# A change to a kernel

A Trainium2 kernel in Tile. Each change is traced through the code before it is run; then its result is given, and at the end why.

## The inputs

From the reference program:

~~~python
kernel_name = 'mk_xattn_ffn_d1_seqx_r2_db2d44'
~~~

The reference program's inputs, by name, type and shape:

~~~text
x: float32 [32, 512, 512]
ctx_1024: float32 [32, 512, 512]
L0_xattn_Wq: float32 [512, 512]
L0_xattn_bq: float32 [512]
L0_xattn_Wk: float32 [512, 512]
L0_xattn_bk: float32 [512]
L0_xattn_Wv: float32 [512, 512]
L0_xattn_bv: float32 [512]
L0_ffn_gate_weight: float32 [8, 512]
L0_ffn_ln_gamma: float32 [512]
L0_ffn_ln_beta: float32 [512]
L0_ffn_wi: float32 [8, 512, 2048]
L0_ffn_wo: float32 [8, 2048, 512]
L0_ffn_conf_w1: float32 [256, 512]
L0_ffn_conf_b1: float32 [256]
L0_ffn_conf_w2: float32 [1, 256]
L0_ffn_conf_b2: float32 [1]
L0_ffn_comp_w: float32 [1, 512]
L0_ffn_comp_b: float32 [1]
~~~

## The kernel

This version passes the check below. Parts that the changes do not touch are left out, as marked.

~~~python
import heapq
from contextlib import ExitStack
import numpy as np
import concourse.bass as bass
import concourse.tile as tile
from concourse import mybir
from concourse._compat import with_exitstack
from concourse.masks import make_identity
F32 = mybir.dt.float32
I32 = mybir.dt.int32
AF = mybir.ActivationFunctionType
ALU = mybir.AluOpType
AX = mybir.AxisListType
P = 128
B, S, D = 32, 512, 512
E, I = 8, 2048
CAP = 1024
TC = S // P
DC = D // P
IC = I // P
EPS = 1e-5
FILTER0 = float(np.exp(4.5j * np.arctan(np.log(1e-10))).real)
UNFILLED = float(1 << 20)
# ... lines 24 to 71 left out
def _bc(ap, shape):
    return ap.to_broadcast(shape)
@with_exitstack
def tile_xattn_ffn(ctx: ExitStack, tc: tile.TileContext, a: dict, gain: float):
# ... lines 76 to 78 left out
    const = ctx.enter_context(tc.tile_pool(name="const", bufs=1))
    dram = ctx.enter_context(tc.tile_pool(name="dram", bufs=1, space=bass.MemoryType.DRAM))
    tokbuf = dram.tile([n_tok, D], F32, name="tokbuf")
    meta = [dram.tile([n_slot, 3], I32, name=f"meta{t}") for t in range(TC)]
    ident = const.tile([P, P], F32, name="ident")
    make_identity(nc, ident)
    gamma = const.tile([P, DC], F32, name="gamma")
    nc.sync.dma_start(gamma, a["gamma"])
    beta = const.tile([P, DC], F32, name="beta")
# ... lines 88 to 90 left out
class Timeline:
    def __init__(self):
        self.heap, self.count = [], 0
    def at(self, t, f, *args):
        heapq.heappush(self.heap, (t, self.count, f, args))
        self.count += 1
    def steps(self, t, dt, gen):
        def step():
            for _ in gen:
                yield dt
        self.at(t, step)
    def run(self):
        while self.heap:
            t, _, f, args = heapq.heappop(self.heap)
            more = f if hasattr(f, "__next__") else f(*args)
            if f is not next and hasattr(more, "__next__"):
                wait = next(more, None)
                if wait is not None:
                    self.at(t + wait, more)
def in_order(tc, first):
    last = {}
    for ins in list(tc.nc.cur_bb.bb.instructions)[first:]:
        prev = last.get(ins.engine)
        if prev is not None:
            tc.add_manual_dep(
                ins, prev,
                mybir.DependencyInfo(mybir.DependencyClass.NoSync, mybir.DependencyReason.DATA),
                reason="planned order",
            )
        last[ins.engine] = ins.name
def rsqrt(nc, pool, x, n, name, most, tag):
    y = pool.tile([P, n], F32, tag=f"rs_y{tag}", bufs=1 + (tag == "n"), name=f"rs_{name}", padded_shape=[P, most])
    bits = pool.tile([P, n], I32, tag=f"rs_i{tag}", bufs=1 + (tag == "n"), name=f"rsi_{name}", padded_shape=[P, most])
# ... lines 124 to 127 left out
    t = pool.tile([P, n], F32, tag=f"rs_t{tag}", bufs=1 + (tag == "n"), name=f"rst_{name}", padded_shape=[P, most])
    for _ in range(3):
# ... lines 130 to 135 left out
def exp(nc, pool, x, n, name, most):
    tile1 = lambda tag, dt: pool.tile([P, n], dt, tag=tag, name=f"{tag}_{name}", padded_shape=[P, most], bufs=1)
# ... lines 138 to 159 left out
def attention_and_routing(tc, a, gain, ident, gamma, beta, tokbuf, meta):
# ... lines 161 to 164 left out
    H = TC // 2
    HS = S // 2
    Q = P // DC
# ... lines 168 to 170 left out
    ROW = 57.5
# ... lines 172 to 174 left out
    with ExitStack() as es:
        pool = lambda name, bufs, **kw: es.enter_context(tc.tile_pool(name=name, bufs=bufs, **kw))
# ... lines 177 to 196 left out
        tt = nc.vector.tensor_tensor
        tok_rows = lambda ap: ap.rearrange("(t p) d -> p t d", p=P)
        rows = lambda ap: ap.rearrange("(c p) n -> p c n", p=P)
        def onward(ap):
            return ap.rearrange("(h w p) d -> w p h d", h=H, p=P)[0]
        def behind(b, ap, h, t, store=False, add=False):
            at_row = bass.IndirectOffsetOnAxis(ap=back[:, b, h : h + 1], axis=0)
            return nc.gpsimd.indirect_dma_start(
                out=ap if store else t,
                out_offset=at_row if store else None,
                in_=t if store else ap,
                in_offset=None if store else at_row,
                bounds_check=n_tok - 1,
                oob_is_err=False,
                **({"compute_op": ALU.add} if add else {}),
            )
        w = [{} for _ in range(B)]
        nmean, vsum, fac, off = (wp.tile([P, B, TC], F32, name=n) for n in ("nmean", "vsum", "fac", "off"))
        wave = wp.tile([P, TC], F32, name="wave")
        fwd = fwdp.tile([P, TC, P], F32, name="fwd")
        fwdq = fwdp.tile([P, 1 + H, 2 * P], F32, name="fwdq")
        inv = wp.tile([P, TC, P], F32, name="inv")
        wt = {n: wtp.tile([P, DC, D], F32, name=f"w{n}") for n in "kvq"}
        bias = wp.tile([P, 3, 2, 2], F32, name="bias")
        signs = wp.tile([P, 4, 1, 2, 2], F32, name="signs")
        plain = {}
        gate = wp.tile([P, DC, Q], F32, name="gate")
        four = wp.tile([P, E], F32, name="four")
        ones = wp.tile([P, P], F32, name="ones")
        tri = [wp.tile([P, P], F32, name=f"tri{way}") for way in range(2)]
        iota8 = wp.tile([P, TC, E], F32, name="iota8")
        iota8m = wp.tile([P, TC, E], F32, name="iota8m")
        entry = wp.tile([P, B, TC, 3], I32, name="entry")
        back = wp.tile([P, B, H], I32, name="back")
        empty = wp.tile([P, E * CAP // P, 3], I32, name="empty")
        before = [None] * (B + 1)
        def load_weight(n):
            p, tag = {"k": (resp, "r"), "v": (resp, "r"), "q": (tokp, "tok")}[n]
            plain[n] = p.tile([P, DC, D], F32, tag=tag, name=f"w{n}_plain")
            nc.sync.dma_start(plain[n], rows(a[f"w{n}"]))
        def turn_weight(n, h, copy):
            copy(
                wt[n][:, :, h * HS : (h + 1) * HS].rearrange("p c (f j) -> p c f j", j=2),
                plain[n].rearrange("p c (j h f) -> p c h f j", j=2, h=2)[:, :, h],
            )
        def offsets():
            plain = nyp.tile([P, 3, 4], F32, tag="nym", name="bias_plain", bufs=1)
            with nc.allow_non_contiguous_dma(reason="one row"):
                for i, n in enumerate("qkv"):
                    nc.scalar.dma_start(plain[:, i], a[f"b{n}"].rearrange("o (g f) -> f (o g)", g=4))
            yield 7.5
            for i, by in enumerate((S * FILTER0, S / gain, S / gain)):
                nc.gpsimd.tensor_scalar(
                    bias[:, i], plain[:, i].rearrange("p (j h) -> p h j", j=2), by, None, ALU.mult
# ... lines 251 to 255 left out
        def small_tables():
# ... lines 257 to 276 left out
            before[0] = sm.tile([P, TC + 1, E], F32, tag="before", name="before_0", bufs=2)
            nc.vector.memset(before[0][:, 0, :], 0.0)
        def load_stats(b):
            p, tag = (tokp, "tokT") if b == 1 else (xsp, "xs")
            w[b]["xs"] = p.tile([P, TC, D], F32, tag=tag, name=f"xs_{b}")
            nc.sync.dma_start(w[b]["xs"], tok_rows(x_in[b]))
        def stats(b, t0, t1):
            def sums(t):
                if t == 0:
                    w[b]["total"] = sm.tile([P, TC], F32, tag="total", name=f"total_{b}")
                x = w[b]["xs"][:, t, :]
                nc.scalar.activation(x, x, AF.Identity, accum_out=w[b]["total"][:, t : t + 1])
            def squares(t):
                x = w[b]["xs"][:, t, :]
                nc.scalar.activation(
                    x, x, AF.Square, bias=nmean[:, b, t : t + 1], accum_out=vsum[:, b, t : t + 1]
                )
# ... lines 294 to 297 left out
        def first_stats(b, t):
            if t == 0:
                w[b]["mx"] = sm.tile([P, TC, 2], F32, tag="mv", name=f"mx_{b}")
            mv = w[b]["mx"]
            st = sm.tile([P, 6], F32, tag="bnst", name=f"bx_{b}_{t}")
            nc.vector.bn_stats(st, w[b]["xs"][:, t, :])
            nc.vector.bn_aggr(mv[:, t, :], st)
            if t == TC - 1:
                nc.vector.tensor_scalar(nmean[:, b, :], mv[:, :, 0], -1.0, None, ALU.mult)
                nc.vector.tensor_scalar(vsum[:, b, :], mv[:, :, 1], float(D), None, ALU.mult)
        def factors(b0, b1):
# ... lines 309 to 311 left out
            tile1 = lambda tag: sm.tile([P, n], F32, tag=tag, name=f"{tag}_{b0}", padded_shape=[P, most], bufs=1)
            v, nm = flat(vsum), flat(nmean)
            arg = sm.tile([P, 2 * n], F32, tag="fa", name=f"fa_{b0}", padded_shape=[P, 2 * most], bufs=1)
# ... lines 315 to 347 left out
        def load_x(b):
            w[b]["x"] = inp.tile([P, TC, D], F32, tag="x", name=f"x_{b}")
            nc.sync.dma_start(w[b]["x"], tok_rows(x_in[b]))
        def load_ctx(b):
            w[b]["ctx"] = c = inp.tile([P, 2, H, D], F32, tag="ctx", name=f"ctx_{b}")
            nc.sync.dma_start(c[:, 0], onward(ctx_in[b]))
            for h in range(H):
                behind(b, flat_rows(ctx_in), h, c[:, 1, h])
        def minus_ctx(b):
            c = w[b]["ctx"][:, 1]
            nc.scalar.activation(c, c, AF.Copy, scale=-1.0)
        def add_ctx(b, i):
            c = w[b]["ctx"]
            nc.gpsimd.dma_start(c[:, i], onward(ctx_in[b]) if i else c[:, 1], accum_op=ALU.add)
        def add_ctx_now(b, i):
            c, to = w[b]["ctx"], w[b]["qs"]
            tt(to[:, i], c[:, 0], c[:, 1], (ALU.add, ALU.subtract)[i])
        def first_fold(j):
            i, k = j % 2, j // 2
            if j == 0:
                w[0]["cs"] = foldp.tile([P, 2, H, D], F32, tag="cs", name="cs_0")
            tt(w[0]["cs"][:, i, k], w[0]["qs"][:, k, 0], w[0]["qs"][:, k, 1], (ALU.add, ALU.subtract)[i])
        def fold_ctx(b, i):
            if i == 0:
                w[b]["cs"] = foldp.tile([P, 2, H, D], F32, tag="cs", name=f"cs_{b}")
            c = w[b]["ctx"]
            tt(w[b]["cs"][:, i], c[:, :, 0], c[:, :, 1], (ALU.add, ALU.subtract)[i])
        def new_qs(b):
            w[b]["qs"] = foldp.tile([P, 2, H, D], F32, tag="qs", name=f"qs_{b}")
        def minus_x(b):
            new_qs(b)
            nc.scalar.activation(w[b]["qs"][:, 1], w[b]["x"][:, H:TC, :], AF.Copy, scale=-1.0)
        def add_x(b, i):
            to = w[b]["x"][:, H:TC, :] if i else w[b]["qs"][:, 1]
            nc.gpsimd.dma_start(to, w[b]["x"][:, 0:H, :], accum_op=ALU.add)
        def add_x_now(b, i):
            if i == 0 and "qs" not in w[b]:
                new_qs(b)
            x = w[b]["x"]
            to = x[:, H:TC, :] if i else w[b]["qs"][:, 1]
            tt(to, x[:, 0:H, :], x[:, H:TC, :], (ALU.subtract, ALU.add)[i])
        def fold_x(b, i):
            x = w[b]["x"]
            tt(w[b]["qs"][:, 0, i, :], x[:, 2, :], x[:, 3, :], (ALU.add, ALU.subtract)[i])
        def signed_x(b, i):
            nc.scalar.activation(w[b]["qs"][:, 0, i, :], w[b]["x"][:, 3, :], AF.Copy, scale=(1.0, -1.0)[i])
        def add_x_quarters(b):
            nc.gpsimd.dma_start(
                w[b]["qs"][:, 0], w[b]["x"][:, 2:3, :].to_broadcast([P, H, D]), accum_op=ALU.add
            )
        def scale(b, t):
            x = w[b]["x"][:, t, :]
            nc.scalar.activation(
                x, x, AF.Identity, bias=off[:, b, t : t + 1], scale=fac[:, b, t : t + 1]
            )
        def forward(b, tag, t, dt):
            def context(ps, dc):
                for i, to in ((0, 0), (2, 3), (1, 1), (3, 2)):
                    nc.tensor.matmul(
                        ps[:, to * P : (to + 1) * P], w[b]["cs"][:, i // 2, i % 2, dc * P : (dc + 1) * P], fwd[:, i, :],
                        start=True, stop=True,
                    )
# ... lines 410 to 422 left out
            def mm(dc):
                if dc == 0:
                    w[b][tag] = fp.tile([P, DC, S], F32, tag=tag, name=f"{tag}_{b}")
                w[b]["ps", tag, dc] = ps = ps_f.tile([P, S], F32, tag="psf", name=f"ps_{tag}_{b}_{dc}")
                (context if tag == "cf" else query)(ps, dc)
# ... lines 428 to 430 left out
        def project(b, n, c, t0, t1, t_blk):
# ... lines 432 to 435 left out
            def mm(ri):
                if ri == 0:
                    w[b][key] = ps_p.tile([P, 2, D], F32, tag="psp", name=f"pp_{n}_{b}_{c}")
                for dc in range(DC):
                    lo = (c * 2 + ri) * P
                    nc.tensor.matmul(
                        w[b][key][:, ri, :], w[b][f][:, dc, lo : lo + P], wt[n][:, dc, :],
                        start=(dc == 0), stop=(dc == DC - 1),
                    )
            def real_rows():
                w[b]["ny", n] = nyp.tile([1, 2, D], F32, tag="ny", name=f"ny_{n}_{b}", bufs=1)
                nc.scalar.copy(w[b]["ny", n], w[b][key][0:1])
            def real_rows_out():
                if "nyid" not in w[b]:
                    w[b]["nyid"] = dr.tile([3, 2 * D], F32, tag="nyid", name=f"nyid_{b}")
                nc.sync.dma_start(w[b]["nyid"][i : i + 1], w[b]["ny", n].rearrange("o l d -> o (l d)"))
            def halves():
                w[b]["xz", n, c] = xzp.tile([P, 2, HS], F32, tag="xz", name=f"xz_{n}_{b}_{c}")
                nc.scalar.copy(w[b]["xz", n, c][:, ::-1, :], w[b][key][:, :, HS:])
            def block(part, op):
                if ("blk", c) not in w[b]:
                    w[b]["blk", c] = blkp.tile(
                        [P, 3, 4, 2 * P], F32, tag=f"blk{c}", name=f"blk{c}_{b}"
                    )
                tt(blk()[:, part], w[b][key][:, :, 0:HS], w[b]["xz", n, c], op)
# ... lines 461 to 469 left out
        def real_lanes(b, t, t_mul, t_out):
            def back_in():
                w[b]["nyi"] = nyp.tile([P, 3, 2, 2, 2], F32, tag="nyi", name=f"nyi_{b}", bufs=1)
                with nc.allow_non_contiguous_dma(reason="two rows"):
                    nc.sync.dma_start(
                        w[b]["nyi"].rearrange("p n l h j -> p (n l) h j"),
                        w[b]["nyid"].rearrange("n (l h f j) -> f (n l) h j", l=2, h=2, j=2),
                    )
            def times(l, r, to, name):
                m = nyp.tile([P, 4, 2, 2, 2], F32, tag="nymm", name=f"nym_{name}_{b}", bufs=1)
# ... lines 480 to 492 left out
            def multiply():
                lane = w[b]["nyi"]
                nc.gpsimd.tensor_tensor(lane[:, :, 0], lane[:, :, 0], bias, ALU.add)
                yield
                yield from times(lane[:, 0], lane[:, 1], lane[:, 0], "qk")
                w[b]["nyo"] = o = nyp.tile([P, 2, 2, 2], F32, tag="nyo", name=f"nyo_{b}", bufs=1)
                yield from times(lane[:, 0], lane[:, 2], o.rearrange("p l j h -> p l h j"), "v")
            def out_again():
                w[b]["nyod"] = dr.tile([P, 8], F32, tag="nyod", name=f"nyod_{b}")
                nc.sync.dma_start(w[b]["nyod"], w[b]["nyo"].rearrange("p l j h -> p (l j h)"))
            def back():
                with nc.allow_non_contiguous_dma(reason="two rows"):
                    marks["row", b] = nc.sync.dma_start(
                        w[b]["y"][0:1, 0].rearrange("o r (g f) -> o (r g) f", f=P),
                        w[b]["nyod"].rearrange("f x -> x f").unsqueeze(0),
                    )
# ... lines 509 to 512 left out
        def matrix_product(b, c, second):
# ... lines 514 to 519 left out
            ab = [
                prodp.tile([P, 2, 2, 4 * n], F32, tag=tag, name=f"{tag}_{name}")
# ... lines 522 to 546 left out
            w[b]["o", c] = o = blkp.tile([P, 4, 2 * n], F32, tag="prod", name=f"o_{name}", bufs=2)
# ... lines 548 to 553 left out
        def components(b, c):
            if c == 0:
                w[b]["y"] = yp.tile([P, 2, 2, D], F32, tag="y", name=f"y_{b}")
            o5 = w[b]["o", c].rearrange("p (r q) (f j) -> p r q j f", r=2, j=2)
            y5 = w[b]["y"][:, c].rearrange("p r (j h f) -> p r j h f", j=2, h=2)
            tt(y5[:, :, :, 0, :], o5[:, :, 0], o5[:, :, 1], ALU.add)
            yield
            tt(y5[:, 0, :, 1, :], o5[:, 1, 0], o5[:, 1, 1], ALU.subtract)
            tt(y5[:, 1, :, 1, :], o5[:, 0, 1], o5[:, 0, 0], ALU.subtract)
            yield
        def inverse(b, c):
            for ri in range(2):
                w[b]["ps", c, ri] = ps = ps_f.tile([P, D], F32, tag="psf", name=f"back_{b}_{c}_{ri}")
                nc.tensor.matmul(ps, inv[:, 2 * c + ri, :], w[b]["y"][:, c, ri, :], start=True, stop=True)
        def sines(b, c):
            if c == 0:
                w[b]["r"] = resp.tile([P, TC, D], F32, tag="r", name=f"r_{b}")
            w[b]["si", c] = si = w[b]["r"][:, 2, :] if c == 0 else w[b]["y"][:, 1, 0, :]
            nc.scalar.copy(si, w[b]["ps", c, 1])
        def part(b, c, i):
            co, si = w[b]["ps", c, 0], w[b]["si", c]
            if c == 0:
                tt(w[b]["r"][:, i, :], co, si, (ALU.add, ALU.subtract)[i])
            else:
                w[b]["odd"] = w[b]["y"][:, 0]
                tt(w[b]["odd"][:, i, :], *((si, co) if i else (co, si)), (ALU.add, ALU.subtract)[i])
        def upper(b):
            tt(w[b]["r"][:, H:TC, :], w[b]["r"][:, 0:H, :], w[b]["odd"], ALU.subtract)
        def lower(b, now=False):
            r = w[b]["r"][:, 0:H, :]
            if now:
                tt(r, r, w[b]["odd"], ALU.add)
            else:
                nc.gpsimd.dma_start(r, w[b]["odd"], accum_op=ALU.add)
        def add_input(b, way):
            r = w[b]["r"]
            if way:
                for h in range(H):
                    behind(b, flat_rows(x_in), h, r[:, 2 * h + 1], add=True)
            else:
                nc.gpsimd.dma_start(r[:, 0::2, :], onward(x_in[b]), accum_op=ALU.add)
        def sums(b):
            if "sum" not in w[b]:
                w[b]["sum"] = sm.tile([P, TC], F32, tag="sum", name=f"sum_{b}")
            return w[b]["sum"]
        def sum_up(b, t):
            r = w[b]["r"][:, t, :]
            nc.scalar.activation(r, r, AF.Identity, accum_out=sums(b)[:, t : t + 1])
        def add_odd(b, t):
            r = w[b]["r"][:, t, :]
            nc.vector.scalar_tensor_tensor(
                r, r, 1.0, w[b]["odd"][:, t % 2, :], ALU.mult, (ALU.add, ALU.subtract)[t // 2],
                accum_out=sums(b)[:, t : t + 1],
            )
        def means(b):
            w[b]["ng"] = sm.tile([P, TC], F32, tag="ng", name=f"ng_{b}")
            nc.scalar.activation(w[b]["ng"], w[b]["sum"], AF.Copy, scale=-1.0 / D)
        def square(b, t):
            if "sq" not in w[b]:
                w[b]["sq"] = sm.tile([P, TC], F32, tag="sq", name=f"sq_{b}")
            if t == 0 and b < B - 1:
                w[b]["tok"] = tokp.tile([P, TC, D], F32, tag="tok", name=f"tok_{b}")
            elif t == 0:
                w[b]["room"] = prodp.tile([P, TC, D], F32, tag="pa", name="room")
            nc.scalar.activation(
                w[b]["tok" if b < B - 1 else "room"][:, t, :], w[b]["r"][:, t, :], AF.Square,
                bias=w[b]["ng"][:, t : t + 1], accum_out=w[b]["sq"][:, t : t + 1],
            )
        def residual(b, t0, t1, t_in):
            for c, t in enumerate((t0, t1)):
                at(t, inverse, b, c)
                at(t + 1.85, sines, b, c)
                at(t + 2.5 + 1.6 * c, part, b, c, 0)
                at(t + 3.1 + 1.6 * c, part, b, c, 1)
            at(t1 + 5.3, upper, b)
            at(t1 + 6.2, lower, b)
            for way in range(2):
                at(t_in + 0.5 * way, add_input, b, way)
        def residual_last(b, t0, t1):
            def twice():
                r = w[b]["r"]
                nc.scalar.copy(r[:, H:TC, :], r[:, 0:H, :])
            for c, t in enumerate((t0, t1)):
                at(t, inverse, b, c)
                at(t + 1.85, sines, b, c)
# ... lines 639 to 646 left out
        def norms(b):
            arg = sm.tile([P, 2, TC], F32, tag="na", name=f"na_{b}")
# ... lines 649 to 656 left out
            w[b]["nm"] = nm = sm.tile([P, 2, TC], F32, tag="nb", name=f"nb_{b}")
            marks["norms"] = tt(nm, r, _bc(w[b]["ng"].unsqueeze(1), [P, 2, TC]), ALU.mult)
            yield
            w[b]["one"] = one = sm.tile([P, TC], F32, tag="n1", name=f"n1_{b}")
            nc.vector.tensor_scalar(one, r[:, 0, :], 1.0, None, ALU.add)
            yield
        def token(b, t):
            if "tok" not in w[b]:
                w[b]["tok"] = tokp.tile([P, TC, D], F32, tag="tok", name=f"tok_{b}")
            nc.scalar.activation(
                w[b]["tok"][:, t, :], w[b]["r"][:, t, :], AF.Identity,
                bias=w[b]["nm"][:, 1, t : t + 1], scale=w[b]["rs"][:, t : t + 1],
            )
        def result(b, t):
            r = w[b]["r"][:, t, :]
            nc.scalar.activation(
                r, r, AF.Identity, bias=w[b]["nm"][:, 0, t : t + 1], scale=w[b]["one"][:, t : t + 1]
            )
        def store_tokens(b):
            marks["tok", b] = nc.sync.dma_start(tok_rows(tokbuf[b * S : (b + 1) * S, :]), w[b]["tok"])
        def store_on(b):
            nc.sync.dma_start(onward(a["out"][b * S : (b + 1) * S, :]), w[b]["r"][:, 0::2, :])
        def store_behind(b, h):
            marks["r", b] = behind(b, a["out"], h, w[b]["r"][:, 2 * h + 1], store=True)
        def transposes(b, dc, ts, psum=None):
            if "tokT" not in w[b]:
                w[b]["tokT"] = tokp.tile([P, DC, S], F32, tag="tokT", name=f"tokT_{b}")
            if ("pt", dc) not in w[b]:
                w[b]["pt", dc] = psum() if psum else ps_t.tile([P, S], F32, tag="pst", name=f"pt_{b}_{dc}")
            for t in ts:
                nc.tensor.transpose(
                    w[b]["pt", dc][:, t * P : (t + 1) * P], w[b]["tok"][:, t, dc * P : (dc + 1) * P], ident
                )
        def turned(b, dc, vector=False):
            to, ps = w[b]["tokT"][:, dc, :], w[b]["pt", dc]
            g, o = gamma[:, dc : dc + 1], beta[:, dc : dc + 1]
            if vector:
                nc.vector.tensor_scalar(to, ps, g, o, ALU.mult, ALU.add)
            else:
                nc.scalar.activation(to, ps, AF.Identity, bias=o, scale=g)
        def logits(b):
            w[b]["lp"] = ps_t.tile([P, S], F32, tag="pst", name=f"lp_{b}")
            for dc in range(DC):
                nc.tensor.matmul(
                    w[b]["lp"][dc * Q : (dc + 1) * Q, :], gate[:, dc, :], w[b]["tokT"][:, dc, :],
                    start=True, stop=True,
                )
        def shares(b):
            w[b]["lps"] = w[b]["tokT"][:, 0, :]
            nc.scalar.copy(w[b]["lps"], w[b]["lp"])
        def add_shares(b):
            w[b]["lg"] = ps_s.tile([P, TC, E], F32, tag="pss", name=f"lg_{b}")
            for t in range(TC):
                nc.tensor.matmul(
                    w[b]["lg"][:, t, :], w[b]["lps"][:, t * P : (t + 1) * P], four, start=True, stop=True
                )
        def choose(b):
            shape = [P, TC, E]
            tile8 = lambda n: sm.tile(shape, F32, tag=n, name=f"{n}_{b}")
            tile1 = lambda n: sm.tile([P, TC], F32, tag=n, name=f"{n}_{b}")
# ... lines 717 to 741 left out
        def ranks(b):
            w[b]["rk"] = rk = ps_s.tile([P, TC, E], F32, tag="pss", name=f"rk_{b}")
            for way in range(2):
                to = rk[:, way::2, :]
                nc.tensor.matmul(to, tri[way], w[b]["hot"][:, way::2, :], start=True, stop=False)
                nc.tensor.matmul(to, ones, before[b][:, way:TC:2, :], start=False, stop=True)
        def weigh(b):
            w[b]["ex"] = ex = sm.tile([P, TC, E], F32, tag="ex", name=f"ex_{b}")
            nc.scalar.activation(ex, w[b]["d"], AF.Exp)
        def place(b):
            den = sm.tile([P, TC], F32, tag="den", name=f"den_{b}")
# ... lines 753 to 759 left out
            rank = sm.tile([P, TC], F32, tag="rank", name=f"rank_{b}")
# ... lines 761 to 766 left out
            w[b]["slot"] = slot = sm.tile([P, TC], I32, tag="slot", name=f"slot_{b}")
            marks["slot"] = tt(slot, top, rank, ALU.add)
            yield
        def count(b):
            if b + 1 < B:
                before[b + 1] = sm.tile([P, TC + 1, E], F32, tag="before", name=f"before_{b + 1}", bufs=2)
                nc.vector.tensor_copy(before[b + 1][:, 0, :], before[b][:, TC, :])
        def scatter(b):
            for t in range(TC):
                nc.gpsimd.indirect_dma_start(
                    out=meta[t],
                    out_offset=bass.IndirectOffsetOnAxis(ap=w[b]["slot"][:, t : t + 1], axis=0),
                    in_=entry[:, b, t, :],
                    in_offset=None,
                    bounds_check=E * CAP - 1,
                    oob_is_err=False,
                )
        pair = {}
        def two(dc):
            if dc % 2 == 0:
                pair[dc // 2] = ps_p.tile([P, 2, S], F32, tag="psp", name=f"pt_pair_{dc // 2}")
            return pair[dc // 2][:, dc % 2, :]
# ... lines 789 to 791 left out
        at(-7.8, load_weight, "k")
        at(-7.7, load_stats, 0)
        at(-7.6, load_stats, 1)
        at(-7.5, load_weight, "v")
        at(-7.4, load_x, 0)
        at(-7.3, offsets)
        at(-7.1, lambda: nc.sync.dma_start(wave, a["wave"]))
        at(-7.0, lambda: nc.sync.dma_start(fwdq, a["fwdq"]))
        at(-6.8, load_weight, "q")
        at(-6.6, small_tables)
        at(3.5, load_ctx, 1)
        at(7.5, load_stats, 2)
        at(24.0, lambda: nc.sync.dma_start(inv, a["inv"]))
        at(24.1, lambda: nc.sync.dma_start(gate[:, :, 0:E], rows(a["gate"])))
        at(29.2, load_x, 1)
        for t in range(TC):
            at(36.0 + 0.1 * t, lambda t=t: nc.sync.dma_start(meta[t].rearrange("(p c) w -> p c w", p=P), empty))
        at(-4.7, new_qs, 0)
        for t, f, *args in (
            (-4.6, add_ctx_now, 0, 0), (-3.5, first_fold, 0), (-2.9, first_fold, 1),
            (-2.3, add_ctx_now, 0, 1), (-1.2, first_fold, 2), (-0.6, first_fold, 3),
            (23.4, minus_ctx, 1), (16.0, add_ctx, 1, 0), (25.0, add_ctx, 1, 1),
            (25.6, add_x_now, 0, 0), (26.7, add_x_now, 0, 1), (27.9, fold_x, 0, 0), (28.5, fold_x, 0, 1),
        ):
            at(t, f, *args)
        for h in range(2):
            at(0.2 + h, turn_weight, "k", h, nc.vector.tensor_copy)
            at(4.2 + 1.3 * h, turn_weight, "v", h, nc.scalar.copy)
            at(15.3 + 1.3 * h, turn_weight, "q", h, nc.scalar.copy)
        for t in range(TC):
            at(22.5 + 0.74 * t, scale, 0, t)
        for b in range(2):
            for t in range(TC):
                at(2.2 + 3.0 * b + 0.75 * t, first_stats, b, t)
        ahead = [(0, 12.6, 19.4), (0, 28.0, 41.1), (0, 59.2, 62.2)]
        ahead += [(b, *t) for b in range(1, B) for t in ((20.4, 26.2), (39.2, 46.8))]
        for b, (row, t0, t1) in zip(range(2, B), ahead):
            stats(b, base[row] + t0, base[row] + t1)
            if b + 1 < B:
                at(base[row] + t1 + 3.0, load_stats, b + 1)
        steps(8.3, 0.21, factors(0, 2))
        steps(44.5, 0.45, factors(2, 4))
        steps(base[2] + 2.0, 0.85, factors(4, 7))
        steps(base[4] + 2.0, 1.7, factors(7, 11))
        steps(base[7] + 2.0, 2.6, factors(11, 17))
        steps(base[12] + 2.0, 3.4, factors(17, 27))
        steps(base[17] + 2.0, 6.0, factors(27, B))
        for b in range(B):
            o = base[b]
            last = b == B - 1
            tx, tn, ta, tf, tl, cf, cl, cn, c0, c1 = {
                0: (36.9, 39.9, 40.1, 49.2, 51.0, 34.6, 37.0, 66.0, 45.0, 67.2),
                1: (27.8, 30.9, 32.0, 40.0, 50.0, 27.5, 30.5, 49.2, 40.0, 53.0),
            }.get(b, (13.2, 17.4, 18.7, 31.0, 40.5, 16.3, 19.4, 41.5, 29.0, 44.5))
            if b + 1 < B:
                for t in range(TC):
                    at(o + tx + 0.74 * t, scale, b + 1, t)
                at(o + tn, minus_x, b + 1)
                if b:
                    at(o + tf + 1.3, add_x_quarters, b + 1)
                for i in range(2):
                    at(o + ta + 0.2 * i, add_x, b + 1, i)
                    at(o + tf + 0.6 * i, signed_x if b else fold_x, b + 1, i)
                    at(o + cf + 1.1 * i, fold_ctx, b + 1, i)
            if b + 2 < B:
                at(o + tl, load_x, b + 2)
                at(o + cl, load_ctx, b + 2)
                at(o + cn, minus_ctx, b + 2)
                at(o + c0, add_ctx, b + 2, 0)
                at(o + c1, add_ctx, b + 2, 1)
            forward(b, "cf", o, 0.875)
            if b == 0:
                times = {"k0": (3.7, 7.15, 12.4), "v0": (10.6, 14.05, 19.3), "k1": (17.5, 20.95, 25.0)}
                times |= {"v1": (24.4, 27.85, 33.0), "q0": (36.6, 40.05, 45.5), "q1": (43.5, 46.95, 51.6)}
                forward(0, "qf", 31.3, 1.31)
            else:
                times = {"k0": (8.75, 12.2, 18.6), "q0": (15.65, 19.1, 24.4), "v0": (24.75, 29.9, 34.6)}
                times |= {"k1": (33.8, 37.7, 42.0), "q1": (41.15, 45.05, 49.6), "v1": (49.5, 53.75, 59.0)}
                forward(b, "qf", o + 3.5, 1.31)
            for n, (t0, t1, tb) in times.items():
                project(b, n[0], int(n[1]), o + t0, o + t1, o + tb)
            if b == 0:
                real_lanes(b, o + 49.0, o + 53.0, o + 60.0)
                pt = 29.2, 51.2, 60.2, 38.2, 61.6, 71.0
            else:
                real_lanes(b, o + 38.9, *((o + 39.5, o + 48.3) if last else (o + 45.0, o + 58.5)))
                if last:
                    pt = 30.6, 40.4, 49.2, 53.0, 62.4, 71.2
                else:
                    pt = 30.6, 41.6, 51.0, 54.4, 64.2, 73.6
            steps(o + pt[0], 1.13, matrix_product(b, 0, False))
            steps(o + pt[1], 1.1, matrix_product(b, 0, True))
            steps(o + pt[2], 0.6, components(b, 0))
            steps(o + pt[3], 1.1, matrix_product(b, 1, False))
            steps(o + pt[4], 1.1, matrix_product(b, 1, True))
            steps(o + pt[5], 0.6, components(b, 1))
            o1, o2 = base[b + 1], base[b + 2]
            if not last:
                residual(b, o1 + 22.6, o1 + 28.2, o1 + 41.0)
                for t in range(TC):
                    at(o1 + 61.7 + 1.31 * t, sum_up, b, t)
                    at(o1 + 66.4 + 0.9 * t, square, b, t)
                at(o1 + 66.35, means, b)
            if b < B - 2:
                for t in range(TC):
                    at(o2 + 26.2 + 0.74 * t, token, b, t)
                    at(o2 + 36.4 + 0.74 * t, result, b, t)
                steps(o2 + 12.5, 0.42, norms(b))
                at(o2 + 30.0, store_tokens, b)
                if b < B - 3:
                    at(o2 + 40.2, store_behind, b, 0)
                    at(o2 + 52.0, store_behind, b, 1)
                    at(o2 + 65.0, store_on, b)
                else:
                    at(o2 + 42.9, store_on, b)
                    at(o2 + 44.5, store_behind, b, 0)
                    at(o2 + 51.0, store_behind, b, 1)
                for dc, (t0, t1) in enumerate(((33.35, 35.5), (37.25, 38.3), (44.6, 45.2), (52.95, 53.6))):
                    at(o2 + t0, transposes, b, dc, range(TC))
                    at(o2 + t1, turned, b, dc)
                lp, sh, lg, ch, cd, ct, rk, we, pl, sc = (
                    (66.25, 70.05, 73.15, 74.0, 0.5, 83.0, 85.65, 89.0, 90.0, 104.5)
                    if b < B - 3
                    else (62.0, 62.9, 63.6, 64.0, 0.25, 67.5, 67.6, 67.2, 68.2, 70.5)
                )
                at(o2 + lp, logits, b)
                at(o2 + sh, shares, b)
                at(o2 + lg, add_shares, b)
                steps(o2 + ch, cd, choose(b))
                at(o2 + ct, count, b)
                at(o2 + rk, ranks, b)
                at(o2 + we, weigh, b)
                steps(o2 + pl, cd, place(b))
                at(o2 + sc, scatter, b)
            elif b == B - 2:
                for t in range(TC):
                    at(end + 15.2 + 0.72 * t, token, b, t)
                    at(end + 25.4 + 0.7 * t, result, b, t)
                steps(end + 12.5, 0.17, norms(b))
                at(end + 17.9, store_tokens, b)
                at(end + 28.3, store_on, b)
                for h in range(H):
                    at(end + 28.3 + (0.1, 1.7)[h], store_behind, b, h)
                for dc in range(DC):
                    other = lambda dc=dc: ps_p.tile([P, 2, S], F32, tag="psp", name=f"pt_{B - 2}_{dc}")[:, 0, :]
                    at(end + 18.0 + 0.9 * dc, transposes, b, dc, range(TC), other if dc % 2 else None)
                    at(end + 18.6 + 0.9 * dc, turned, b, dc)
                at(end + 22.1, logits, b)
                at(end + 22.5, shares, b)
                at(end + 23.2, add_shares, b)
                steps(end + 23.6, 0.17, choose(b))
                at(end + 25.6, ranks, b)
                at(end + 25.7, count, b)
                at(end + 25.3, weigh, b)
                steps(end + 26.0, 0.2, place(b))
                at(end + 27.8, scatter, b)
            else:
                residual_last(b, o + 57.15, end + 15.6)
                for t in range(TC):
                    at(end + 22.3 + 0.72 * t, square, b, t)
                steps(end + 25.1, 0.19, norms(b))
                for t in range(TC):
                    at(end + 28.2 + 0.72 * t, token, b, t)
                    at(end + 40.7 + 0.72 * t, result, b, t)
                    for dc in range(DC):
                        at(end + 31.5 + 0.72 * t, transposes, b, dc, (t,), lambda dc=dc: two(dc))
                at(end + 31.1, store_tokens, b)
                at(end + 43.6, store_on, b)
                for h in range(H):
                    at(end + 43.6 + (0.1, 1.7)[h], store_behind, b, h)
                for dc in range(DC):
                    at(end + 34.5 + 0.7 * (dc // 2), turned, b, dc, dc % 2 == 1)
                at(end + 36.0, logits, b)
                at(end + 37.1, shares, b)
                at(end + 37.8, add_shares, b)
                steps(end + 38.2, 0.22, choose(b))
                at(end + 40.6, ranks, b)
                at(end + 39.7, weigh, b)
                steps(end + 41.6, 0.22, place(b))
                at(end + 43.3, scatter, b)
        plan.run()
        in_order(tc, first)
        return marks
P1, P2, P3, P4, P5, P6, P7 = (0, 0), (1, 2), (6, 3), (3, 6), (4, 4), (5, 5), (2, 1)
def sums_a(nc, s):
    tt = nc.vector.tensor_tensor
    tt(s(4), s(2), s(3), ALU.add)
    tt(s(5), s(4), s(0), ALU.subtract)
    tt(s(6), s(1), s(5), ALU.subtract)
    return tt(s(2), s(0), s(2), ALU.subtract)
def sums_b(nc, s, b12=None):
    tt = nc.vector.tensor_tensor
    b12 = s(1) if b12 is None else b12
    tt(s(4), b12, s(0), ALU.subtract)
    tt(s(5), s(3), s(4), ALU.subtract)
    tt(s(6), s(2), s(5), ALU.subtract)
    tt(s(1), s(3), b12, ALU.subtract)
class Blocks:
    def __init__(self, nc, room, a, b):
        self.nc = nc
        self.a = [a(0, 0), a(0, 1), a(1, 0), a(1, 1)] + [room[:, i] for i in range(3)]
        self.b = [b(0, 0), room[:, 6], b(1, 0), b(1, 1)] + [room[:, i] for i in range(3, 6)]
        sums_a(nc, lambda s: self.a[s])
        sums_b(nc, lambda s: self.b[s], b(0, 1))
    def product(self, psum, temp, name):
        nc, tt = self.nc, self.nc.vector.tensor_tensor
        banks = [psum.tile([P, 4, P], F32, tag="r", name=f"s{i}_{name}") for i in range(2)]
        out = temp.tile([P, 4, P], F32, tag="q", name=f"q_{name}", bufs=1)
        for (x, y), bank, at in (
            (P1, 0, 0), (P2, 0, 1), (P6, 0, 2), (P5, 1, 0), (P7, 1, 1), (P3, 1, 2), (P4, 1, 3)
        ):
            for i in range(4):
                nc.tensor.matmul(
                    banks[bank][:, at], self.a[x][:, i], self.b[y][:, i], start=(i == 0), stop=(i == 3)
                )
        one, two = banks
        both = [P, 2, P]
        nc.scalar.copy(out[:, 2], one[:, 0])
        tt(out[:, 0::3], one[:, 1:3], _bc(out[:, 2:3], both), ALU.add)
        tt(out[:, 1:3], two[:, 0:2], _bc(out[:, 3:4], both), ALU.add)
        tt(out[:, 3], two[:, 0], out[:, 2], ALU.add)
        tt(out[:, 1:3], two[:, 2:4], out[:, 1:3], ALU.add)
        return out.rearrange("p (m d) n -> p m (d n)", m=2)
def block_product(
    nc, psum, temp, name, lhs, rhs, k, out=(None,) * 4, then=(None,) * 4, deep={}, ahead={}
):
    tt = nc.vector.tensor_tensor
    def product(n, which):
        if n in ahead:
            ahead[n]()
        if n in deep:
            return deep[n]()
        to = psum.tile([P, 2, 256], F32, tag="r", name=f"r{n}_{name}")
        a, b = which
        for m in range(2):
            for i in range(k):
                nc.tensor.matmul(to[:, m, :], lhs(a, m, i), rhs(b, i), start=(i == 0), stop=(i == k - 1))
        return to
    tile = lambda tag, **kw: temp.tile([P, 2, 256], F32, tag=tag, name=f"{tag}_{name}", **kw)
    c = list(out)
    def result(i, place, x, y):
        c[i] = place if c[i] is None else c[i]
        tt(c[i], x, y, ALU.add)
        if then[i] is not None:
            then[i]()
    p1, u2, u3 = tile("p1"), tile("u2"), tile("u3", bufs=1)
    nc.scalar.copy(p1, product(1, P1))
    p2 = product(2, P2)
    tt(u2, product(6, P6), p1, ALU.add)
    result(0, p1, p2, p1)
    tt(u3, product(7, P7), u2, ALU.add)
    p5 = product(5, P5)
    tt(u2, p5, u2, ALU.add)
    result(3, tile("u4", bufs=1) if c[3] is None else None, p5, u3)
    result(2, u3, product(4, P4), u3)
    result(1, u2, product(3, P3), u2)
    return c
def experts(tc, a, ident, gamma, beta, tokbuf, meta, marks):
    nc = tc.nc
    after = lambda i: tc.issue_after(getattr(i, "ins", i))
    n_tok = B * S
    SC = CAP // P
    H = min(512, CAP)
    HC = H // P
    G = 4
    N = 256
    with ExitStack() as es:
        pool = lambda name, bufs, **kw: es.enter_context(tc.tile_pool(name=name, bufs=bufs, **kw))
        wip = pool("wip", 1)
        wop = pool("wop", 1)
        hp = pool("hp", 1)
        gp = pool("gp", 5)
        tmp = pool("tmp", 2)
        tp = pool("tp", 1)
        mp = pool("mp", 1)
        ps_r = pool("ps_r", 6, space=bass.MemoryType.PSUM)
        ps_x = pool("ps_x", 2, space=bass.MemoryType.PSUM)
        def load_wi(e, g):
            t = wip.tile([P, 7, 2, N], F32, tag=f"wi{g}", name=f"wi_{e}_{g}")
            for h in range(2):
                cut = a["wi"][e][:, (h * G + g) * N : (h * G + g + 1) * N]
                nc.sync.dma_start(
                    t[:, 2 * h : 2 * h + 2].rearrange("p s k i -> p (s k) i"),
                    cut.rearrange("(c p) i -> p c i", p=P),
                )
            return t
        def sum_wi(t):
            sums_a(nc, lambda s: t[:, s])
            return t
        def load_wo(e):
            t = [wop.tile([P, 2 * G, N], F32, tag=f"wo{s}", name=f"wo_{e}_{s}") for s in range(7)]
            for s in range(4):
                i, d = divmod(s, 2)
                cut = a["wo"][e][i * I // 2 : (i + 1) * I // 2, d * N : (d + 1) * N]
                nc.sync.dma_start(t[s], cut.rearrange("(k p) d -> p k d", p=P))
            return t
        def sum_wo(t):
            for h in range(2):
                sums_b(nc, lambda s: t[s][:, h * G : (h + 1) * G])
            return t
        with after(marks["row", B - 2]):
            wi = [load_wi(0, g) for g in range(G - 1)]
        with after(marks["row", B - 1]):
            wi.append(load_wi(0, G - 1))
            wo = load_wo(0)
        for g, t in enumerate(wi):
            with after(marks["norms" if g < 2 else "slot"]):
                sum_wi(t)
        ms = tp.tile([P, 14 * N], I32, tag="xt", name="ms")[:, 0 : TC * E * SC * 3]
        ms = ms.rearrange("p (t s w) -> p t s w", t=TC, w=3)
        for t in range(TC):
            nc.sync.dma_start(
                ms[:, t].rearrange("p (e c) w -> p e c w", c=SC),
                meta[t].rearrange("(e p c) w -> p e c w", p=P, c=SC),
            )
        both = gp.tile([P, 2, E * SC, 3], I32, tag="g", name="both", padded_shape=[P, 2, E * SC, 4])
        ids = mp.tile([P, 2, E, SC], I32, name="ids")
        wgt = mp.tile([P, E, SC], F32, name="wgt")
        for to, words, view, op in (
            (ids.rearrange("p w e c -> p (e c) w"), slice(0, 2), lambda t: t, ALU.min),
            (wgt.rearrange("p e c -> p (e c)").unsqueeze(2), slice(2, 3), lambda t: t.bitcast(F32), ALU.max),
        ):
            src, mid = view(ms)[:, :, :, words], view(both)[:, :, :, words]
            nc.vector.tensor_tensor(mid, src[:, 0:2], src[:, 2:4], op)
            nc.vector.tensor_tensor(to, mid[:, 0], mid[:, 1], op)
        tid, gid = ids[:, 0], ids[:, 1]
        nc.vector.tensor_scalar(gid, gid, float(n_tok - 1), None, ALU.min)
        def gather(e, half):
            toks = []
            for c in range(half * HC, (half + 1) * HC):
                t = gp.tile([P, D], F32, tag="g", name=f"g_{e}_{c}")
                nc.gpsimd.indirect_dma_start(
                    out=t,
                    out_offset=None,
                    in_=tokbuf,
                    in_offset=bass.IndirectOffsetOnAxis(ap=gid[:, e, c : c + 1], axis=0),
                    bounds_check=n_tok - 1,
                    oob_is_err=False,
                )
                toks.append(t)
            return toks
        def turn(e, half, toks):
            t = tp.tile([P, 7, 2, N], F32, tag="xt", name=f"xt_{e}_{half}")
            for dc in range(DC):
                pt = ps_x.tile([P, H], F32, tag="psx", name=f"ept_{e}_{half}_{dc}")
                for j in range(HC):
                    nc.tensor.transpose(
                        pt[:, j * P : (j + 1) * P], toks[j][:, dc * P : (dc + 1) * P], ident
                    )
                h, k = divmod(dc, 2)
                nc.scalar.activation(
                    t[:, 2 * h : 2 * h + 2, k, :], pt.rearrange("p (s n) -> p s n", s=2), AF.Identity,
                    bias=beta[:, dc : dc + 1], scale=gamma[:, dc : dc + 1],
                )
            sums_b(nc, lambda s: t[:, s])
            return t
        def finish(e, half, c):
            for s in range(HC):
                h, m = divmod(s, 2)
                col = half * HC + s
                o = gp.tile([P, D], F32, tag="g", name=f"o_{e}_{col}")
                for d in range(2):
                    nc.scalar.activation(
                        o[:, d * N : (d + 1) * N], c[2 * h + d][:, m, :], AF.Copy, scale=wgt[:, e, col : col + 1]
                    )
                nc.gpsimd.indirect_dma_start(
                    out=a["out"],
                    out_offset=bass.IndirectOffsetOnAxis(ap=tid[:, e, col : col + 1], axis=0),
                    in_=o,
                    in_offset=None,
                    bounds_check=n_tok - 1,
                    oob_is_err=False,
                    compute_op=ALU.add,
                )
        xt = turn(0, 0, gather(0, 0))
        hid = hp.tile([P, G, 7, 2, N], F32, name="hid")
        for e in range(E):
            for half in range(CAP // H):
                last = half == CAP // H - 1
                nxt = (e, half + 1) if not last else (e + 1, 0) if e + 1 < E else None
                for g in range(G):
                    h = hid[:, g]
                    out = [h[:, s] for s in (0, 2, 1, 3)]
                    block_product(
                        nc, ps_r, tmp, f"{e}_{half}_{g}",
                        lambda s, m, k: wi[g][:, s, k, m * P : (m + 1) * P],
                        lambda s, k: xt[:, s, k, :], 2, out,
                        [lambda o=o: nc.scalar.activation(o, o, AF.Gelu) for o in out],
                    )
                    done = sums_a(nc, lambda s: h[:, s])
                    if e == half == 0 and g == 1:
                        with after(done):
                            sum_wo(wo)
                if last and e + 1 < E:
                    wi = [sum_wi(load_wi(e + 1, g)) for g in range(G)]
                toks = gather(*nxt) if nxt is not None else None
                sub = {}
                def halve(n, a, b):
                    room = tp.tile([P, 7, 4, P], F32, tag="xt", name=f"sums_{e}_{half}_{n}")
                    right = wo[b].rearrange("p (g q) (d n) -> p q g d n", q=2, d=2)
                    sub[n] = Blocks(
                        nc, room, lambda m, q: hid[:, :, a, q, m * P : (m + 1) * P],
                        lambda q, d: right[:, q, :, d, :],
                    )
                def turn_next():
                    nonlocal xt
                    if nxt is not None:
                        xt = turn(*nxt, toks)
                c = block_product(
                    nc, ps_r, tmp, f"{e}_{half}_o",
                    lambda s, m, k: hid[:, k // 2, s, k % 2, m * P : (m + 1) * P],
                    lambda s, k: wo[s][:, k, :], 2 * G,
                    deep={n: lambda n=n: sub[n].product(ps_r, tmp, f"{e}_{half}_{n}") for n in (2, 7, 4)},
                    ahead={
                        1: lambda: halve(2, *P2), 6: lambda: halve(7, *P7), 5: lambda: halve(4, *P4),
                        3: turn_next,
                    },
                )
                if last and e + 1 < E:
                    wo = sum_wo(load_wo(e + 1))
                finish(e, half, c)
def _build(inputs):
    import concourse.bacc as bacc
    table, gain = _constants()
    g = lambda name: np.ascontiguousarray(inputs[name])
    t = lambda name: np.ascontiguousarray(np.asarray(inputs[name]).T)
    arrays = {
        "x": g("x"),
        "ctx": g("ctx_1024"),
        "wq": t("L0_xattn_Wq"),
        "wk": t("L0_xattn_Wk"),
        "wv": t("L0_xattn_Wv"),
        "bq": g("L0_xattn_bq").reshape(1, D),
        "bk": g("L0_xattn_bk").reshape(1, D),
        "bv": g("L0_xattn_bv").reshape(1, D),
        "gate": t("L0_ffn_gate_weight"),
        "gamma": np.ascontiguousarray(g("L0_ffn_ln_gamma").reshape(DC, P).T),
        "beta": np.ascontiguousarray(g("L0_ffn_ln_beta").reshape(DC, P).T),
        "wi": g("L0_ffn_wi"),
        "wo": g("L0_ffn_wo"),
        **table,
    }
    nc = bacc.Bacc("TRN2", target_bir_lowering=False, num_devices=1)
    args = {
        n: nc.dram_tensor(f"in_{n}", v.shape, mybir.dt.from_np(v.dtype), kind="ExternalInput").ap()
        for n, v in arrays.items()
    }
    args["out"] = nc.dram_tensor("out_0", (B * S, D), F32, kind="ExternalOutput").ap()
    with tile.TileContext(nc) as tc:
        tile_xattn_ffn(tc, args, gain)
    return nc, {f"in_{n}": v for n, v in arrays.items()}
def kernel(**inputs):
    from concourse.bass_utils import run_bass_kernel_spmd as run
    nc, arrays = _build(inputs)
    r = run(nc, [arrays], core_ids=[0])
    return r.results[0]["out_0"].reshape(B, S, D)
~~~

## The check

Each version is built for the chip and then run in the instruction-level simulator with its race detector on. The run must end, and the outputs must be finite and agree with the reference within bounds. A version can fail by a data race, a semaphore race, a deadlock, NaN or inf, wrong values, a read of memory that it has not written, or a refusal by the build. The simulator fills memory that was never written with NaN and refuses most reads of bytes that still belong to an earlier tile. Tile gives a tile its slot at its first write; tiles of one tag take their slots in the order in which the code first writes them, while other ready work may be reordered; a deadlock over slots is found when the kernel is built.

## Change 1, to the kernel above

~~~diff
--- before.py
+++ after.py
@@ -989,8 +989,8 @@
 class Blocks:
     def __init__(self, nc, room, a, b):
         self.nc = nc
-        self.a = [a(0, 0), a(0, 1), a(1, 0), a(1, 1)] + [room[:, i] for i in range(3)]
-        self.b = [b(0, 0), room[:, 6], b(1, 0), b(1, 1)] + [room[:, i] for i in range(3, 6)]
+        self.a = [a(0, 0), a(0, 1), a(1, 0), a(1, 1)] + room[0:3]
+        self.b = [b(0, 0), room[6], b(1, 0), b(1, 1)] + room[3:6]
         sums_a(nc, lambda s: self.a[s])
         sums_b(nc, lambda s: self.b[s], b(0, 1))
     def product(self, psum, temp, name):
@@ -1037,12 +1037,19 @@
     p1, u2, u3 = tile("p1"), tile("u2"), tile("u3", bufs=1)
     nc.scalar.copy(p1, product(1, P1))
     p2 = product(2, P2)
-    tt(u2, product(6, P6), p1, ALU.add)
-    result(0, p1, p2, p1)
+    if 6 in deep:
+        fourth = tile("u4", bufs=1)
+        result(0, fourth, p2, p1)
+        tt(u2, product(6, P6), p1, ALU.add)
+        fourth = p1
+    else:
+        tt(u2, product(6, P6), p1, ALU.add)
+        result(0, p1, p2, p1)
+        fourth = tile("u4", bufs=1) if c[3] is None else None
     tt(u3, product(7, P7), u2, ALU.add)
     p5 = product(5, P5)
     tt(u2, p5, u2, ALU.add)
-    result(3, tile("u4", bufs=1) if c[3] is None else None, p5, u3)
+    result(3, fourth, p5, u3)
     result(2, u3, product(4, P4), u3)
     result(1, u2, product(3, P3), u2)
     return c
@@ -1184,15 +1191,26 @@
                             sum_wo(wo)
                 if last and e + 1 < E:
                     wi = [sum_wi(load_wi(e + 1, g)) for g in range(G)]
-                toks = gather(*nxt) if nxt is not None else None
-                sub = {}
+                toks, sub = [], {}
+                small = [
+                    pl.tile([P, 4, P], F32, tag=tag, name=f"small{i}_{e}_{half}")
+                    for i, (pl, tag) in enumerate([(gp, "g")] * 5 + [(tmp, "p1"), (tmp, "u2")])
+                ]
                 def halve(n, a, b):
-                    room = tp.tile([P, 7, 4, P], F32, tag="xt", name=f"sums_{e}_{half}_{n}")
+                    if n == 6:
+                        room = small
+                    else:
+                        room = tp.tile([P, 7, 4, P], F32, tag="xt", name=f"sums_{e}_{half}_{n}")
+                        room = [room[:, i] for i in range(7)]
                     right = wo[b].rearrange("p (g q) (d n) -> p q g d n", q=2, d=2)
                     sub[n] = Blocks(
                         nc, room, lambda m, q: hid[:, :, a, q, m * P : (m + 1) * P],
                         lambda q, d: right[:, q, :, d, :],
                     )
+                def behind_seventh():
+                    halve(4, *P4)
+                    if nxt is not None:
+                        toks.extend(gather(*nxt))
                 def turn_next():
                     nonlocal xt
                     if nxt is not None:
@@ -1201,10 +1219,10 @@
                     nc, ps_r, tmp, f"{e}_{half}_o",
                     lambda s, m, k: hid[:, k // 2, s, k % 2, m * P : (m + 1) * P],
                     lambda s, k: wo[s][:, k, :], 2 * G,
-                    deep={n: lambda n=n: sub[n].product(ps_r, tmp, f"{e}_{half}_{n}") for n in (2, 7, 4)},
+                    deep={n: lambda n=n: sub[n].product(ps_r, tmp, f"{e}_{half}_{n}") for n in (2, 6, 7, 4)},
                     ahead={
-                        1: lambda: halve(2, *P2), 6: lambda: halve(7, *P7), 5: lambda: halve(4, *P4),
-                        3: turn_next,
+                        1: lambda: halve(2, *P2), 2: lambda: halve(6, *P6), 6: lambda: halve(7, *P7),
+                        5: behind_seventh, 3: turn_next,
                     },
                 )
                 if last and e + 1 < E:
~~~

### Trace

1. The hunks, in order.
 - `Blocks.__init__`: `room` changes from one tile indexed `room[:, i]` to a list of seven [P,4,P] operands.
 - `block_product`: where `6 in deep`, result 0 goes to the `u4` tile before product 6, and `p1` becomes the place of result 3. Tags `p1`, `u2`, `u3`, `u4` and `q` are touched.
 - `experts`, first part: seven `small` tiles are made, five of tag `g` in `gp`, one of `p1` and one of `u2` in `tmp`. `halve` picks `small` for n == 6 and an `xt` tile otherwise. `gather` moves into `behind_seventh`.
 - `experts`, second part: product 6 joins `deep`, `ahead[2]` becomes `halve(6, *P6)`, and `ahead[5]` becomes `behind_seventh`.

2. Shapes and list arithmetic. `a(0,0)` is `hid[:, :, a, q, m*P:...]`, which is [P,4,P] with G = 4. `b` is `right[:, q, :, d, :]`, also [P,4,P]. Each `small` tile is [P,4,P] F32. `room[0:3]` and `room[3:6]` are lists in both branches, so `+` joins lists to give seven entries each for `self.a` and `self.b`. `self.a[x][:, i]` gives a [P,P] matmul operand from a tile or a view alike. Legal.

3. Tag sizes. A `g` tile is D*4 = 2048 bytes per partition, and `both` is padded to 2*64*4*4 = 2048. A `small` tile is 4*128*4 = 2048. `p1` and `u2` tiles are 2*256*4 = 2048. `q` and `u4` already had one slot each. Nothing grows.

4. Is every `small` tile written before a matmul reads it? `sums_a` writes s(4), s(5), s(6), which are small[0..2]. `sums_b` writes s(4), s(5), s(6), which are small[3], small[4], small[5], and then s(1), which is `room[6]`, small[6]. Inside it, s(1) is only a destination, because `b12` is given as `b(0, 1)`. All seven are written in the constructor, ahead of `product`. Closed by `sums_b(nc, lambda s: self.b[s], b(0, 1))`.

5. In-place damage. `sums_a` ends with `tt(s(2), s(0), s(2), ALU.subtract)`, so for n = 6 it overwrites part of `hid[:, :, 6]`. Which other product reads slot 6 of hid? The left indices are P1 0, P2 1, P6 6, P3 3, P4 4, P5 5, P7 2. Only P6 reads 6. On the right, wo[3] belongs to P6 alone and is only read. The next half rewrites hid[6] in its g loop before use. No value is lost.

6. Order of the second-level calls, for e = 0, half = 0. Product 1 runs `halve(2)` (room in `xt`), does its matmuls, and copies into `p1`. Product 2 runs `halve(6)` into `small`, then `sub[2].product`. `result(0, fourth, p2, p1)` follows. Product 6 runs `halve(7)` (a new `xt` room), then `sub[6].product`. Product 7 runs next, then `behind_seventh` with `halve(4)`, product 5, product 4, `turn_next`, product 3. `xt` has one slot: room 2 is last read in `sub[2].product`, before room 7 is written; room 7 ends in product 7, before room 4; room 4 ends in product 4, before `turn_next`. While the first-level product 6 still needs its sums, they sit in `small`, not in `xt`. No cycle.

7. The `q` tag has one slot. p2 is a view of q_2. Would q_6 need the slot while p2 is unread? In the deep branch `result(0, fourth, p2, p1)` is traced before `product(6, P6)`, so q_2's last reader precedes q_6's first write. q_6 is read by `tt(u2, ...)` before q_7; q_7 is read by `tt(u3, ...)` before q_4. The moved result 0 is the line that prevents a deadlock here.

8. The `p1` tag, two slots. Write order: p1 of g = 0 to 3, the block's p1 (the scalar copy), then small[5] in `halve(6)`. The block's p1 stays live through `finish`, so it holds one slot. small[5] takes the other, freed by g = 3's p1, whose last read is its own result 0. small[5] ends with `sub[6].product`, so the next half's g = 0 has a slot. In the last half nothing follows.

9. The `u2` tag, two slots. small[6] is first written in `halve(6)`; the block's u2 is first written at `tt(u2, product(6, P6), p1, ALU.add)`. Two live tiles fit two slots, g = 3's u2 being released after its result 1. The previous half's u2, read by `finish`, comes earlier in the code.

10. The `g` tag, five slots. In the first half, `both` is consumed by the ids and the four gathered tiles by `turn(0, 0, ...)`. The five `small` then take all five slots. `gather` writes four tiles only in `behind_seventh`, traced after `sub[6].product`, the last reader of `small`. Had the gathers stayed ahead of the block, could they block `small`? They do not stay there: `toks.extend(gather(*nxt))` stands after product 7. `turn_next` reads toks at product 3, and then `finish` writes four o tiles: one into the fifth slot, the others once the transposes release theirs. In a middle half (e = 3, half 0), the previous o tiles free their slots when their scatters end, which depends on nothing later. In the last half `nxt` is None and no gather runs. Every slot wait points backwards in the code.

11. Late filling of `toks`. Product 5's `ahead` runs before product 3's, so the list has four entries when `turn(*nxt, toks)` is called. The lambdas are called within the same iteration, so no closure sees another half's `small`.

12. Algebra. result 0 = p2 + p1 in u4; u2 = p6 + p1 reads p1 unmodified; u3 = p7 + u2; u2 = p5 + u2; result 3 = p5 + u3 written into p1 after both of p1's reads; results 2 and 1 are unchanged. `finish` uses `c[2*h+d]`, each [P,2,256]. For the g products `deep` is empty, and the else branch gives the old sequence; `c[3]` is set there, so `fourth` is None and unused. The sums stay F32, so one more second-level product adds only rounding.

13. PSUM. `sub[6].product` takes two `r` banks of six, each [P,4,P] F32 = 2 KiB. Its groups in a bank run one after another, each with its first matmul `start=True`. The Trainium skill's PSUM page says `first_mm` clears bits over the whole bank but not data, so closed groups keep their sums. At most two banks of the product are live with p5 or another result, within six.

14. Weighing. No fault was found. The riskiest new access is the reuse of all five `g` slots, with `p1` and `u2`, for product 6's sums; it is closed by placing `gather` after product 7, while `q` is closed by result 0 ahead of product 6. What remains is a little doubt about rounding and scheduling. The forecast is a pass.

Verdict before the run: it passes the check (chance of passing: 90 in 100).

### Result

The version passed the check. It also gave the right result on a Trainium2 chip.

## Why change 1 passed

A near version deadlocked:

~~~text
DeadlockException: Deadlock detected!
Tile wi_1_0_14702 (needed by I-14703, InstDMACopy from kernel.py::1073) is waiting for a slot of tag 'wi0' of pool 'wip' (bufs=1); all of that tag's slots are held by wi_0_0_13846.
Tile wi_1_1_14709 (needed by I-14710, InstDMACopy from kernel.py::1073) is waiting for a slot of tag 'wi1' of pool 'wip' (bufs=1); all of that tag's slots are held by wi_0_1_13849.
Tile wi_1_2_14716 (needed by I-14717, InstDMACopy from kernel.py::1073) is waiting for a slot of tag 'wi2' of pool 'wip' (bufs=1); all of that tag's slots are held by wi_0_2_13852.
[cut]
~~~

From that version to this one:

~~~diff
--- before.py
+++ after.py
@@ -1038,10 +1038,17 @@
     nc.scalar.copy(p1, product(1, P1))
     p2 = product(2, P2)
-    tt(u2, product(6, P6), p1, ALU.add)
-    result(0, p1, p2, p1)
+    if 6 in deep:
+        fourth = tile("u4", bufs=1)
+        result(0, fourth, p2, p1)
+        tt(u2, product(6, P6), p1, ALU.add)
+        fourth = p1
+    else:
+        tt(u2, product(6, P6), p1, ALU.add)
+        result(0, p1, p2, p1)
+        fourth = tile("u4", bufs=1) if c[3] is None else None
     tt(u3, product(7, P7), u2, ALU.add)
     p5 = product(5, P5)
     tt(u2, p5, u2, ALU.add)
-    result(3, tile("u4", bufs=1) if c[3] is None else None, p5, u3)
+    result(3, fourth, p5, u3)
     result(2, u3, product(4, P4), u3)
     result(1, u2, product(3, P3), u2)
~~~

The place most easily broken is the `q` tag, which has one slot: `out = temp.tile([P, 4, P], F32, tag="q", ..., bufs=1)`. With product 6 now in `deep`, product 2 and product 6 each return a view of a `q` tile. The line that keeps this right is `result(0, fourth, p2, p1)`, placed before `tt(u2, product(6, P6), p1, ALU.add)`: the last read of product 2's tile precedes the first write of product 6's.

The near version had those two steps the other way round. Product 6's `q` then waited for a slot held by product 2's, whose reader came after the instruction that consumed product 6. That reader, `result(0, p1, p2, p1)`, also overwrote `p1`, which the instruction consuming product 6 must read first, so it could not run ahead of it. The cycle follows from the code.

The printed message, which is cut, names only `wi0` to `wi2` waiting for slots held by the first expert's tiles. Likely these are consequences: the second half of expert 0 still reads `wi` and cannot get past the stuck block. The only differing lines are this reorder and the places of results 0 and 3.

Putting result 0 in `u4` leaves `p1` intact for the sum with product 6; result 3 goes into `p1` after both reads.

The trace in hindsight. The forecast was right. Step 7 decided it: it found the one-slot `q` and the moved result 0.

Step 5 is false: "P6 6, P3 3, P4 4, P5 5" should be P6 5, P3 6, P4 3, P5 4. So "overwrites part of `hid[:, :, 6]`" is slot 5, "Only P6 reads 6" is wrong since P3 reads 6, and "wo[3] belongs to P6 alone" is wrong since P6 uses `wo[5]` and P3 uses `wo[3]`. The conclusion stands with 5: P6 alone reads left slot 5, and the next half's `sums_a` rewrites it.

The result settles step 14's doubt about rounding and scheduling for this run.

To carry over. When another product joins those that return a view of a one-slot tile, check that the previous view's last read is written in the code before the new product's first write, and that the new place of that result does not overwrite an operand still needed.
